# A change to a kernel

A Trainium2 kernel in raw Bass. Each change is traced through the code before it is run; then its result is given, and at the end why.

## The kernel

This version passes the check below. Parts that the changes do not touch are left out, as marked.

~~~python
from contextlib import ExitStack
import concourse.bass as bass
from concourse import mybir
F32 = mybir.dt.float32
F32R = mybir.dt.float32r
BF16 = mybir.dt.bfloat16
F16 = mybir.dt.float16
I32 = mybir.dt.int32
ALU = mybir.AluOpType
ACT = mybir.ActivationFunctionType
AX = mybir.AxisListType.X
MAGIC = 12582912.0
EPS = 1e-5
LOWEST = -3.4028234663852886e38
class Signal:
    def __init__(self, nc, ctx, name, order, step=1):
        self.sem = ctx.enter_context(nc.semaphore(name))
# ... lines 18 to 24 left out
def f32(ap):
    return ap.bitcast(F32)
def mm3(e, dst, lh, ll, rh, rl, start, stop):
    e.matmul(dst, ll, rh, start=start, stop=False)
    e.matmul(dst, lh, rl, start=False, stop=False)
    return e.matmul(dst, lh, rh, start=False, stop=stop)
# ... lines 31 to 52 left out
KS = [s for s in range(64) if s // 2 % 2 == 1]
VS = [s for s in range(64) if s // 2 % 2 == 0]
KV_BANKS = [0, 1, 2, 3, 6]
# ... lines 56 to 65 left out
W_ORDER = [("q", n) for n in range(8)]
# ... lines 67 to 81 left out
H_SCALE = 1024.0
UP_LOAD_AT = {(62, 0): 0, (62, 1): 1, (62, 2): 2, (62, 3): 3, (63, 0): 4, (63, 3): 5, (64, 0): 6, (64, 1): 7}
def build_in(nc, ctx, A, out):
    def alloc(stack, name, shape, dt=F32):
        return stack.enter_context(nc.sbuf_tensor(name, shape, dt))
# ... lines 87 to 93 stand in the diff
    x3_d = nc.dram_tensor("x3_scratch", [8, 128, 1024], F32, kind="Internal").ap()
    def bank(b):
        return ps[:, b, :]
    def pair(b):
        return fl(ps[:, b:b + 2, :])
    identf = alloc(ctx, "identf", [128, 128])
    sm = alloc(ctx, "sm", [128, 4, 20])
    scal = alloc(ctx, "scal", [128, 16])
    small = alloc(ctx, "small", [128, 176])
    vsc = alloc(ctx, "vsc", [128, 24])
    vso = alloc(ctx, "vso", [128, 16])
# ... lines 105 to 110 stand in the diff
    scan = alloc(ctx, "scan", [128, 7, 512])
    x_lo = alloc(ctx, "x_lo", [128, 4, 1024])
    one = ExitStack()
    raw = alloc(one, "raw", [128, 3, 1024])
    spare = alloc(one, "spare", [128, 2, 1024], F32R)
    x_hi = alloc(one, "x_hi", [128, 4, 1024])
    slots = alloc(one, "slots", [128, 8, 2, 1024], F32R)
    wh = alloc(one, "wh", [128, 2, 1024], F32R)
    wl = alloc(one, "wl", [128, 2, 1024], F32R)
    cosk = alloc(one, "cosk", [128, 1024])
    sink = alloc(one, "sink", [128, 1024])
    u_sb = alloc(one, "u_sb", [128, 2, 512])
    t_sb = alloc(one, "t_sb", [128, 512])
# ... lines 124 to 130 stand in the diff
    vhl_sb = alloc(kv, "vhl_sb", [128, 2, 2, 512], F16)
    kv.close()
    ts_sb = alloc(one, "ts_sb", [128, 2, 512], F32R)
    l0 = ExitStack()
    identb = alloc(l0, "identb", [128, 128], BF16)
    onesb = alloc(l0, "onesb", [128, 128], F16)
# ... lines 137 to 144 left out
    two = ExitStack()
    xa = x_lo
    wqh = alloc(two, "wqh", [128, 3, 512], F16)
    alloc(two, "wqh_pad", [128, 1536], F16)
    wql = alloc(two, "wql", [128, 3, 512], F16)
    alloc(two, "wql_pad", [128, 1536], F16)
    araw = alloc(two, "araw", [128, 4, 512])
    hTb = alloc(two, "hTb", [128, 4, 2, 2, 128], F16)
# ... lines 153 to 164 stand in the diff
    hTc = alloc(two, "hTc", [128, 4, 2, 2, 128], F16)
    alloc(two, "hTc_pad", [128, 2048], F16)
    pT = alloc(two, "pT", [128, 2, 16, 512], F16)
    st = alloc(two, "st", [128, 4, 20])
    alloc(two, "pad4", [128, 432])
    hTa = alloc(two, "hTa", [128, 4, 2, 4, 128], F16)
    alloc(two, "hTa_pad", [128, 4096], F16)
# ... lines 172 to 174 left out
    ua = alloc(two, "ua", [128, 512])
# ... lines 176 to 232 left out
    def split_dst(key, hl):
        n = int(key[1:])
        if key[0] == "c":
            return slot(n, hl)
        return (wl if hl else wh)[:, n % 2, :]
# ... lines 238 to 250 left out
    def w_raw(n):
        r = W_SLOT[n]
        return araw[:, r, :] if r < 4 else araw2[:, r - 4, :]
# ... lines 254 to 305 left out
    heads = range(64)
    t_kv = signal("t_kv", [k for s in range(64) for k in ([(s, j) for j in range(7)] if s % 32 == 31 else []) + [s]])
# ... lines 308 to 313 stand in the diff
    t_fl = signal("t_fl", [(i, nh) for i in range(8) for nh in range(2)])
    t_q = signal("t_q", [(H, w) for H in range(64) for w in range(4)])
# ... lines 316 to 321 left out
    t_l3 = signal("t_l3", [(i, nh) for i in range(8) for nh in range(2)])
# ... lines 323 to 328 stand in the diff
    v_h = signal("v_h", LNS[:24])
# ... lines 330 to 332 left out
    v_bq = signal("v_bq", [f"x{n}" for n in range(16)])
# ... lines 334 to 341 stand in the diff
    v_x2 = signal("v_x2", [(i, nh) for i in range(8) for nh in range(2)])
    v_qr = signal("v_qr", heads)
    v_max = signal("v_max", range(256))
    v_nmax = signal("v_nmax", range(256))
# ... lines 346 to 355 left out
    v_lbz = signal("v_lbz", ["lbr"])
# ... lines 357 to 362 stand in the diff
    a_q = signal("a_q", range(16))
    a_a1T = signal("a_a1T", range(8))
# ... lines 365 to 370 left out
    a_exp = signal("a_exp", range(256))
# ... lines 372 to 381 left out
    p_klo = signal("p_klo", KS)
# ... lines 383 to 386 left out
    p_qlo = signal("p_qlo", heads)
    p_ws = signal("p_ws", range(len(W_ORDER)))
# ... lines 389 to 398 left out
    d_khl = [signal(f"d_khl{o}", [s for s in KS if s % 2 == o] + [("h", i) for i in range(8)], 16)
# ... lines 400 to 409 left out
    d_k = [signal(f"d_k{r}", [G for G in range(16) if G % 2 == r], 16) for r in range(2)]
    d_v = signal("d_v", range(16), 16)
    d_m = [signal(f"d_m{i}", range(2), 16) for i in range(4)]
# ... lines 413 to 419 left out
        elif key in LO_ON_DVE:
# ... lines 421 to 431 left out
    def sync_program(e):
# ... lines 433 to 437 left out
        def load(name, dst):
            e.dma_start(dst, A[name]).then_inc(d_const[name].sem, 16)
        def store(s):
            o = s % 2
# ... lines 442 to 448 stand in the diff
        for key in ("w0", "c0", "c1", "w1", "c2", "c3", "c4", "c5", "c6", "c7"):
            load_raw(key)
        e.dma_start(cosk[:, :], A["cosk"]).then_inc(d_tabk.sem, 16)
        e.dma_start(sink[:, :], A["sink"]).then_inc(d_tabk.sem, 16)
# ... lines 453 to 466 left out
        for group in steps():
# ... lines 468 to 501 left out
                e.dma_start(ctab[:, :], A["bias"]).then_inc(d_const["bias"].sem, 16)
# ... lines 503 to 518 left out
        for key in ("c22", "c23", "w32", "w33"):
# ... lines 520 to 523 left out
        def store_h(tile):
            b, i = tile // 4, tile % 4
            for j in range(2):
                e.wait_ge(v_klo.sem, v_klo[tile, j])
                e.dma_start(h_d[b, :, i, j, :, :], hst[:, j, :, :]).then_inc(d_khl[j].sem, 16)
        def load_w(key):
# ... lines 530 to 534 left out
            e.dma_start(w_raw(n), w_src(key)).then_inc(d_ar[W_SLOT[n]].sem, 16)
        def load_h(b, w):
            e.wait_ge(d_khl[w // 2].sem, d_khl[w // 2]["h", 4 * b + 3])
            e.dma_start(hT_part(w), h_d[b, :, :, w // 2, :, w % 2 * 256:w % 2 * 256 + 256].rearrange(
                "p i l (k t) -> p i l k t", k=2)).then_inc(d_h[w].sem, 16)
        def load_k(G):
# ... lines 541 to 547 stand in the diff
                    e.wait_ge(t_av.sem, t_av[4 * (G - 1) + 3])
                e.dma_start_transpose(vsb[:, :, :], v_d[G].rearrange("p a b -> p (a b)")).then_inc(d_v.sem, 16)
# ... lines 550 to 555 left out
        def load_mask(b, i):
            e.dma_start(mask[:, i, :], A["mask"][b * 4 + i]).then_inc(d_m[i].sem, 16)
# ... lines 558 to 562 left out
        def load_up(k):
# ... lines 564 to 567 left out
            elif k == 1:
                e.wait_ge(p_qlo.sem, p_qlo.last)
# ... lines 570 to 608 left out
        e.dma_start(cosq[:, :], A["cosq"]).then_inc(d_tabq.sem, 16)
        e.dma_start(sinq[:, :], A["sinq"]).then_inc(d_tabq.sem, 16)
# ... lines 611 to 682 left out
    def tensor_program(e):
        def kv_products(group):
            b = group[0] // 32
            for k, s in group_order(group):
                c = 8 * b + k
                if len(group) > 1 and s == group[0]:
                    e.wait_ge(a_hi.sem, a_hi[f"c{c}"])
                    lo_done(e, f"c{c}")
                n, half = s // 2, s % 2
                if k == 0 and half == 0:
                    e.wait_ge(a_hi.sem, a_hi[f"w{n}"])
                    lo_done(e, f"w{n}")
                if k == 0 and s >= 5:
                    if s - 5 in KS:
                        e.wait_ge(v_kr.sem, v_kr[s - 5])
                    else:
                        e.wait_ge(v_klo.sem, v_klo[s - 5])
                m = mm3(e, bank(KV_BANKS[s % 5]), wh[:, n % 2, k * 128:k * 128 + 128], wl[:, n % 2, k * 128:k * 128 + 128],
                        slot(c, 0)[:, half * 512:half * 512 + 512], slot(c, 1)[:, half * 512:half * 512 + 512],
# ... lines 702 to 709 stand in the diff
                e.wait_ge(a_a1T.sem, a_a1T[tile - 1])
            if tile == 4:
                e.wait_ge(v_l0.sem, v_l0[0, 6, 0])
            pb = bank(7).bitcast(BF16)
# ... lines 714 to 716 left out
        def sum_product(b):
# ... lines 718 to 720 left out
            else:
                e.wait_ge(v_l0.sem, v_l0[0, 7, 0])
            for nh in range(2):
                e.matmul(bank(4 + nh), onesb[:, :], sums()[:, nh * 512:nh * 512 + 512], start=True, stop=True).then_inc(
                    t_l0.sem, 1)
        def l0_product(b):
            e.wait_ge(a_a1T.sem, a_a1T[4 * b + 3])
            e.wait_ge(v_bq.sem, v_bq[f"x{8 * b + 7}"])
            for n in range(8):
# ... lines 730 to 732 left out
                elif n:
                    e.wait_ge(v_l0.sem, v_l0[b, n - 3, 0])
# ... lines 735 to 772 left out
        def router_end(b):
            e.wait_ge(v_rt.sem, v_rt[b, 2])
            if b == 0:
                e.wait_ge(v_ws.sem, v_ws["w", 0])
                e.wait_ge(d_router.sem, d_router.last)
                e.wait_ge(a_a1T.sem, a_a1T[7])
# ... lines 779 to 784 left out
        for group in steps():
            s = group[0]
            if s in L0_AT:
                l0_product(L0_AT[s])
# ... lines 789 to 794 stand in the diff
                ffn_turn(FFN_TURN_AT[s])
        square_sums("w")
        def lora_t(b):
            if b == 0:
                e.wait_ge(a_hi.sem, a_hi["w32"])
                e.wait_ge(v_lo.sem, v_lo["w32"])
                e.wait_ge(v_l0.sem, v_l0[1, 6, 0])
# ... lines 802 to 813 left out
        def ffn_half(tile, nh):
            if (tile, nh) == (2, 0):
                e.wait_ge(v_kr.sem, v_kr[63])
# ... lines 817 to 884 left out
        def q_part(H, w, bk=5):
# ... lines 886 to 901 left out
        def scores(n):
            H, i = n // 4, n % 4
            G, o = H // 4, H % 2
# ... lines 905 to 1066 left out
    def vector_program(e):
        def tt(dst, a, b, op):
            return e.tensor_tensor(dst, a, b, op)
        def split_lo(key):
            e.wait_ge(a_hi.sem, a_hi[key])
            tt(split_dst(key, 1), raw[:, RAW_SLOT[key], :], f32(split_dst(key, 0)), ALU.subtract).then_inc(v_lo.sem, 1)
        def rope(src, cos, sin, u, t):
# ... lines 1074 to 1079 stand in the diff
            e.bn_stats(c[:, 0:6], x[:, 0:512])
            e.bn_stats(c[:, 6:12], x[:, 512:1024]).then_inc(v_ln.sem, 1)
# ... lines 1082 to 1084 left out
            e.tensor_scalar(c[:, 14:15], c[:, 13:14], EPS, None, ALU.add).then_inc(v_ln.sem, 1)
            e.wait_ge(a_sqrt.sem, a_sqrt[n])
            e.reciprocal(c[:, 16:17], c[:, 15:16]).then_inc(v_ln.sem, 1)
# ... lines 1088 to 1090 left out
            e.tensor_scalar(c[:, 18:19], c[:, 17:18], -0.5, 1.5, ALU.mult, ALU.add).then_inc(v_ln.sem, 1)
# ... lines 1092 to 1094 left out
            elif key[0] == "h":
                e.tensor_scalar(c[:, 19:20], c[:, 18:19], c[:, 16:17], H_SCALE, ALU.mult, ALU.mult).then_inc(v_ln.sem, 1)
# ... lines 1097 to 1101 left out
        def kv_end(s):
            o = s % 2
            e.wait_ge(t_kv.sem, t_kv[s])
            if s not in KS:
                v_scale(s)
                return
            cs = slice(s % 2 * 512, s % 2 * 512 + 512)
            if s == KS[0]:
# ... lines 1110 to 1116 stand in the diff
            e.reduce_max(c[:, o:o + 1], bank(KV_BANKS[s % 5]), AX, apply_absolute_value=True).then_inc(v_sc.sem, 1)
            if o == 0:
                return
            e.wait_ge(v_sc.sem, v_sc[G, 1])
            e.tensor_scalar(c[:, 2:3], c[:, 0:1], c[:, 1:2], 2.0 ** -90, ALU.max, ALU.max).then_inc(v_sc.sem, 1)
            e.wait_ge(v_sc.sem, v_sc[G, 2])
            e.tensor_scalar(c[:, 3:4].bitcast(I32), c[:, 2:3].bitcast(I32), 0x7F800000, None,
                            ALU.bitwise_and).then_inc(v_sc.sem, 1)
            e.wait_ge(v_sc.sem, v_sc[G, 3])
            e.tensor_scalar(c[:, 4:5], c[:, 3:4], 2.0 ** -14, None, ALU.mult).then_inc(v_sc.sem, 1)
            e.wait_ge(v_sc.sem, v_sc[G, 4])
            e.tensor_scalar(vsc[:, G:G + 1], c[:, 4:5], 2.0 ** -15, None, ALU.mult).then_inc(v_sc.sem, 1)
            e.reciprocal(c[:, 5:6], c[:, 4:5]).then_inc(v_sc.sem, 1)
        def v_end(s):
            e.wait_ge(a_vh.sem, a_vh[s])
            e.scalar_tensor_tensor(out=vhl(s % 2, 1), in0=bank(KV_BANKS[s % 5]), scalar=vsc[:, 21:22], in1=vhl(s % 2, 0),
                                   op0=ALU.mult, op1=ALU.subtract).then_inc(v_klo.sem, 1)
# ... lines 1134 to 1138 left out
        def x_quantise(tile):
            h = temp(("x", tile))
            e.wait_ge(v_h.sem, v_h["x", tile])
            e.tensor_scalar(h, h, scal[:, 1:2], MAGIC, ALU.add, ALU.add).then_inc(v_q.sem, 1)
# ... lines 1143 to 1224 left out
        def lora_scale(b):
            e.wait_ge(t_lt.sem, t_lt[b])
            e.wait_ge(v_rt.sem, v_rt[b, 7])
            if b == 0:
                e.wait_ge(p_klo.sem, p_klo[62])
            e.tensor_scalar(u_sb[:, 0, :], bank(7), small[:, 37 + b:38 + b], None, ALU.mult).then_inc(v_ts.sem, 1)
            e.wait_ge(a_ts.sem, a_ts[b])
            tt(ts_sb[:, 1, :], u_sb[:, 0, :], f32(ts_sb[:, 0, :]), ALU.subtract).then_inc(v_tl.sem, 1)
        def ffn_add(tile):
            x = x_tile(tile)
            for nh in range(2):
# ... lines 1236 to 1239 left out
                tt(xs, bank(FFN_BANKS[tile][nh]), xs, ALU.add).then_inc(v_x2.sem, 1)
# ... lines 1241 to 1247 left out
        def h_lo(tile):
            for j in range(2):
                e.wait_ge(a_khi.sem, a_khi[tile, j])
# ... lines 1251 to 1261 stand in the diff
            e.reciprocal(sc[:, 12:12 + m], sc[:, 9:9 + m]).then_inc(v_ws.sem, 1)
            e.wait_ge(v_ws.sem, v_ws[what, first + 2])
# ... lines 1264 to 1274 stand in the diff
            tt(sc[:, 32:48], sc[:, 48:64], sc[:, 48:64], ALU.mult).then_inc(v_ws.sem, 1)
        def output_sums():
            e.wait_ge(t_rt.sem, t_rt["v"])
            e.tensor_reduce(sc[:, 0:1], ps[:, 7, 0:64], AX, ALU.add).then_inc(v_ws.sem, 1)
            e.tensor_reduce(sc[:, 1:3], ps[:, 7, 64:80].rearrange("p (a b) -> p a b", a=2), AX, ALU.add).then_inc(v_ws.sem, 1)
            bound(3, "v", 3)
        def output_scales():
            floor_roots(3, "v", 5)
            e.tensor_scalar(sc[:, 17:18], sc[:, 12:13], 2.0 ** 14, None, ALU.mult).then_inc(v_ws.sem, 1)
            e.tensor_scalar(sc[:, 20:22], sc[:, 13:15], 2.0 ** 13, None, ALU.mult).then_inc(v_ws.sem, 1)
            e.tensor_scalar(sc[:, 30:32], sc[:, 10:12], sc[:, 9:10], 2.0 ** -27, ALU.mult, ALU.mult).then_inc(v_ws.sem, 1)
            e.wait_ge(v_ws.sem, v_ws["v", 9])
            for b in range(2):
                m = e.tensor_scalar(vso[:, 8 * b:8 * b + 8], vsc[:, 8 * b:8 * b + 8], sc[:, 20 + b:21 + b], None, ALU.mult)
            m.then_inc(v_ws.sem, 1)
        e.memset(twos[:, :], 2.0)
        for key in SPLIT_ORDER[:10]:
# ... lines 1292 to 1298 left out
        tt(scal[:, 8:9], scal[:, 0:1], scal[:, 2:3], ALU.mult).then_inc(v_scal.sem, 1)
        e.wait_ge(v_scal.sem, v_scal[0])
        e.tensor_scalar(scal[:, 9:10], scal[:, 6:7], scal[:, 7:8], 1024.0, ALU.mult, ALU.mult).then_inc(v_scal.sem, 1)
        e.wait_ge(v_scal.sem, v_scal[1])
        for group in steps():
# ... lines 1304 to 1312 left out
                    split_lo(f"c{c}")
            if len(group) > 1:
# ... lines 1315 to 1323 stand in the diff
                kv_end(s)
                split_lo("c9")
            elif s == 31:
                split_lo("w17")
                split_lo("c10")
                kv_end(s)
                split_lo("c11")
            elif s == 63:
                kv_end(s)
            elif s == 62:
                kv_end(s)
                split_lo("c17")
                split_lo("c18")
            else:
# ... lines 1338 to 1343 stand in the diff
                    split_lo("c16")
# ... lines 1345 to 1407 left out
        def q_end(H, bk=5):
            e.wait_ge(t_q.sem, t_q[H, 3])
# ... lines 1410 to 1418 stand in the diff
        def scores_max(n):
            H, i = n // 4, n % 4
# ... lines 1421 to 1431 stand in the diff
            e.wait_ge(a_exp.sem, a_exp[n])
            e.reciprocal(c[:, 12 + i:13 + i], c[:, 8 + i:9 + i]).then_inc(v_rs.sem, 1)
            e.wait_ge(v_rs.sem, v_rs[n, 0])
            e.tensor_scalar(c[:, 16 + i:17 + i], c[:, 12 + i:13 + i], 32768.0, None, ALU.mult).then_inc(v_rs.sem, 1)
        def p_lo(n):
            i, r = n % 4, n % 3
            e.wait_ge(a_ph.sem, a_ph[n])
            e.scalar_tensor_tensor(out=pp[:, r, 1024:2048], in0=psb[:, r, :], scalar=st[:, n // 4 % 4, 16 + i:17 + i],
                                   in1=pp[:, r, 0:1024], op0=ALU.mult, op1=ALU.subtract).then_inc(v_pl.sem, 1)
        def o_lo(H):
            e.wait_ge(a_o.sem, a_o[H])
            e.scalar_tensor_tensor(out=osb[:, H % 3, 1, :], in0=bank(4), scalar=vso[:, H // 4:H // 4 + 1],
                                   in1=osb[:, H % 3, 0, :], op0=ALU.mult, op1=ALU.subtract).then_inc(v_olo.sem, 1)
        def wo_add(q, i):
# ... lines 1446 to 1452 left out
            e.scalar_tensor_tensor(out=xs, in0=bank(6 + i % 2), scalar=sc[:, 30 + (q - 2) // 32:31 + (q - 2) // 32], in1=xs,
                                   op0=ALU.mult, op1=ALU.add).then_inc(v_xa.sem, 1)
# ... lines 1455 to 1540 left out
        for i in range(8):
# ... lines 1542 to 1546 left out
            tt(zts[32:64, sl, :], ps[32:64, 6, 0:128], f32(zts[32:64, sl, :]), ALU.subtract).then_inc(v_zl.sem, 1)
# ... lines 1548 to 1551 left out
            for nh in range(2):
# ... lines 1553 to 1555 left out
                tt(y[:, sl, nh * 512:nh * 512 + 512], bank(bks[nh]), x3[:, i % 3, nh * 512:nh * 512 + 512],
                   ALU.add).then_inc(v_y.sem, 1)
    def scalar_program(e):
        def split_hi(key):
            n, r = int(key[1:]), RAW_SLOT[key]
# ... lines 1561 to 1567 stand in the diff
            o = s % 2
            if s in KS:
                e.wait_ge(p_ku.sem, p_ku[s])
                if s > 3:
                    e.wait_ge(d_khl[o].sem, d_khl[o][s - 4])
                e.copy(khl[:, o, 0, :], u_sb[:, o, :]).then_inc(a_khi.sem, 1)
            elif o == 1:
                e.wait_ge(v_sc.sem, v_sc[s // 4, 6])
                for r in (s - 1, s):
                    if r > 3:
                        e.wait_ge(d_vhl[r % 2].sem, d_vhl[r % 2][r - 4])
                    e.activation(vhl(r % 2, 0), bank(KV_BANKS[r % 5]), ACT.Copy, scale=vsc[:, 21:22]).then_inc(a_vh.sem, 1)
        def root(key):
# ... lines 1581 to 1584 left out
        def row_sum(tile):
# ... lines 1586 to 1588 left out
            e.activation(a_sb[:, tile % 2, :], temp(("x", tile)), ACT.Identity, bias=scal[:, 10:11],
                         accum_out=small[:, tile:tile + 1]).then_inc(a_rs.sem, 1)
# ... lines 1591 to 1597 left out
        def a_end(tile):
# ... lines 1599 to 1602 left out
            e.copy(a1T[:, :, i * 128:i * 128 + 128],
                   bank(7).bitcast(BF16).rearrange("p (k t) -> p k t", k=8)).then_inc(a_a1T.sem, 1)
# ... lines 1605 to 1612 left out
        def router_exp(b):
            e.wait_ge(v_rt.sem, v_rt[b, 5])
            e.activation(small[:, 24:32], small[:, 16:24], ACT.Exp, bias=small[:, 33:34],
                         accum_out=small[:, 34:35]).then_inc(a_rt.sem, 1)
        def lora_hi(b):
# ... lines 1618 to 1623 left out
            e.copy(ts_sb[:, 0, :], u_sb[:, 0, :]).then_inc(a_ts.sem, 1)
        def h_hi(tile):
            e.wait_ge(t_htr.sem, t_htr["h", tile])
            for j in range(2):
                e.wait_ge(d_khl[j].sem, d_khl[j][("h", tile - 1) if tile else 62 + j])
                e.copy(hst[:, j, 0, :], bank(4 + j)).then_inc(a_khi.sem, 1)
# ... lines 1630 to 1637 stand in the diff
                for c in range(12, 16):
                    split_hi(f"c{c}")
# ... lines 1640 to 1645 stand in the diff
                split_hi("c17")
                split_hi("c18")
            elif s == 31:
                split_hi("w17")
                split_hi("c10")
                split_hi("c11")
            elif s == 63:
# ... lines 1653 to 1658 stand in the diff
                row_sum(X_QUANTISE_AT[s - 1])
            if s in C_QUANTISE_AT:
                c_scale(C_QUANTISE_AT[s])
            for r in group:
                kv_end(r)
# ... lines 1664 to 1758 left out
        def q_hi(H):
# ... lines 1760 to 1762 left out
            e.copy(qsb[:, H % 2, 0, :], ua[:, :]).then_inc(a_qhi.sem, 1)
        def exp(n):
            H, i = n // 4, n % 4
# ... lines 1766 to 1772 stand in the diff
            if n > 2:
                e.wait_ge(d_pt[(n - 3) % 4].sem, d_pt[(n - 3) % 4][(n - 3) // 4])
            e.activation(pp[:, r, 0:1024], psb[:, r, :], ACT.Copy, scale=st[:, n // 4 % 4, 16 + i:17 + i]).then_inc(a_ph.sem, 1)
        def o_hi(H):
# ... lines 1777 to 1780 left out
            e.activation(osb[:, H % 3, 0, :], bank(4), ACT.Copy, scale=vso[:, H // 4:H // 4 + 1]).then_inc(a_o.sem, 1)
# ... lines 1782 to 1849 left out
        for i in range(8):
# ... lines 1851 to 1856 left out
            e.copy(zts[:, i % 2, :], ps[:, 6, 0:128]).then_inc(a_z.sem, 1)
            if 1 <= i < 7:
                gate_copy(i + 1)
    def gpsimd_program(e):
        def split_lo(key):
            e.wait_ge(a_hi.sem, a_hi[key])
            e.tensor_tensor(split_dst(key, 1), raw[:, RAW_SLOT[key], :], f32(split_dst(key, 0)),
                            ALU.subtract).then_inc(p_lo.sem, 1)
        def kv_end(s):
            if s not in KS:
                return
            u = u_sb[:, s % 2, :]
# ... lines 1869 to 1875 stand in the diff
                e.wait_ge(v_l0.sem, v_l0[0, 7, 0])
            if n % 8 > 1:
                e.wait_ge(p_cs.sem, p_cs[n - 1])
            e.tensor_tensor(sums(), bq[:, 0, :] if n % 8 == 1 else sums(), bq[:, n % 8, :], ALU.add).then_inc(p_cs.sem, 1)
        def bias(tile):
            x = x_tile(tile)
            e.wait_ge(v_h.sem, v_h["f", tile])
            if tile == 0:
                e.wait_ge(d_const["bias"].sem, 16)
            e.tensor_tensor(x, x, ctab[:, :], ALU.add).then_inc(p_xb.sem, 1)
        for group in steps():
            for s in group:
# ... lines 1888 to 1892 left out
                if s in BIAS_AT:
                    bias(BIAS_AT[s])
        bias(4)
        bias(5)
        def scale_w(n):
            if n < len(W_ORDER):
# ... lines 1899 to 1908 stand in the diff
            e.wait_ge(a_whi.sem, a_whi[n])
            e.tensor_tensor(w_dst(key, 1), w_raw(n), w_dst(key, 0), ALU.subtract).then_inc(p_wlo.sem, 1)
        def q_lo(H):
# ... lines 1912 to 1918 stand in the diff
        for n in range(4):
# ... lines 1920 to 1925 left out
        for p in range(66):
            for w in range(4):
                if (p == 0 and w < 2) or 1 <= p <= 60 or (61 <= p <= 63 and w < 2):
                    split_w(next(splits))
                if UP_AT.get((p, w)) in p_up.value:
                    k = UP_AT[p, w]
                    e.wait_ge(a_up.sem, a_up[k])
                    e.tensor_tensor(up(k, 1), raw3(k), f32(up(k, 0)), ALU.subtract).then_inc(p_up.sem, 1)
# ... lines 1934 to 1937 left out
            if p == 63:
# ... lines 1939 to 1941 left out
                e.tensor_tensor(ag[:, :, 1, :], ag_raw[:, :].rearrange("p (k m) -> p k m", k=8), f32(ag[:, :, 0, :]),
                                ALU.subtract).then_inc(p_ag.sem, 1)
            if p == 64:
                e.wait_ge(a_lb.sem, a_lb["lb"])
                e.wait_ge(p_up.sem, p_up.last)
                e.tensor_tensor(lbs[64:96, :], lbr[64:96, :], f32(lbs[64:96, :]), ALU.subtract).then_inc(p_lb.sem, 1)
# ... lines 1948 to 1953 left out
def kernel(**inp):
# ... lines 1955 to 1961 left out
    ctx = f["ctx_4096"]
# ... lines 1963 to 1966 left out
    inv = (np.float32(1.0) / (np.float64(10000.0) ** (np.arange(0, 128, 2, dtype=np.float32) / np.float32(128)))
           .astype(np.float32)).astype(np.float32)
    ang = (np.arange(1024, dtype=np.float32)[None, :] * inv[:, None]).astype(np.float32)
    cos, sin = np.cos(ang.astype(np.float64)), np.sin(ang.astype(np.float64))
# ... lines 1971 to 1978 stand in the diff
    onehot[np.arange(128), np.arange(128) // 16] = 1
    rb = np.concatenate([np.tile(f["L0_ffn_router_b"][None, :], (128, 1)), onehot], 1)
    eb = np.concatenate([np.tile(f["L1_ffn_expert_bias"][None, :], (128, 1)), np.ones((128, 4), np.float32)], 1)
    arrays = {
        "identf": np.eye(128, dtype=np.float32),
        "identb": np.eye(128).astype(ml_dtypes.bfloat16),
# ... lines 1985 to 1989 left out
        "scal": np.tile(scal[None, :], (128, 1)),
# ... lines 1991 to 1994 left out
        "bias": np.tile(f["L0_ffn_b"][None, :], (128, 1)),
# ... lines 1996 to 1999 left out
        "up": f["L1_ffn_W_up"].T.reshape(8, 128, 1024),
# ... lines 2001 to 2007 stand in the diff
    o = nc.dram_tensor("out_0", (8, 128, 1024), F32, kind="ExternalOutput").ap()
# ... lines 2009 to 2011 left out
~~~

## The check

Each version is built for the chip and then run in the instruction-level simulator with its race detector on. The run must end, and the outputs must be finite and agree with the reference within bounds. A version can fail by a data race, a semaphore race, a deadlock, NaN or inf, wrong values, a read of memory that it has not written, or a refusal by the build. The simulator fills memory that was never written with NaN and refuses most reads of bytes that still belong to an earlier tile.

## Change 1, to the kernel above

~~~diff
--- before.py
+++ after.py
@@ -87,7 +87,7 @@
     def signal(name, order, step=1):
         return Signal(nc, ctx, name, list(order), step)
     ps = ctx.enter_context(nc.psum_tensor("ps", [128, 8, 512], F32))
-    k_d = nc.dram_tensor("k_scratch", [16, 128, 2, 1024], F32, kind="Internal").ap()
+    k_d = nc.dram_tensor("k_scratch", [16, 128, 2, 1024], F16, kind="Internal").ap()
     v_d = nc.dram_tensor("v_scratch", [16, 128, 2, 1024], F16, kind="Internal").ap()
     h_d = nc.dram_tensor("h_scratch", [2, 128, 4, 2, 2, 512], F16, kind="Internal").ap()
     x2_d = nc.dram_tensor("x2_scratch", [8, 128, 1024], F32, kind="Internal").ap()
@@ -105,6 +105,9 @@
     twos = alloc(ctx, "twos", [128, 128])
     squares = alloc(ctx, "squares", [128, 128])
     sc = alloc(ctx, "sc", [128, 64])
+    ksq = alloc(ctx, "ksq", [128, 24])
+    kst = alloc(ctx, "kst", [128, 40])
+    ksc = alloc(ctx, "ksc", [128, 16])
     more = ExitStack()
     araw2 = alloc(more, "araw2", [128, 4, 512])
     more.close()
@@ -124,7 +127,9 @@
     staged = ExitStack()
     hst = alloc(staged, "hst", [128, 2, 2, 512], F16)
     staged.close()
-    khl = alloc(one, "khl", [128, 2, 2, 512], F32R)
+    khl = alloc(one, "khl", [128, 2, 2, 512], F16)
+    junk = alloc(one, "junk", [128, 1024], BF16)
+    alloc(one, "junk_pad", [128, 1024], F16)
     ctab = alloc(one, "ctab", [128, 1024])
     tmp = alloc(one, "tmp", [128, 3, 1024])
     kv = ExitStack()
@@ -153,12 +158,14 @@
     alloc(two, "hTb_pad", [128, 2048], F16)
     woh = alloc(two, "woh", [128, 2, 2, 512], F16)
     alloc(two, "woh_pad", [128, 2048], F16)
-    ksb = alloc(two, "ksb", [128, 2, 2, 1024], F32R)
+    ksb = alloc(two, "ksb", [128, 2, 2, 1024], F16)
+    alloc(two, "ksb_pad", [128, 4096], F16)
     mask = alloc(two, "mask", [128, 4, 1024])
     cosq = alloc(two, "cosq", [128, 512])
     sinq = alloc(two, "sinq", [128, 512])
     psb = alloc(two, "psb", [128, 3, 1024])
-    qsb = alloc(two, "qsb", [128, 2, 2, 512], F32R)
+    qsb = alloc(two, "qsb", [128, 2, 2, 512], F16)
+    alloc(two, "qsb_pad", [128, 2048], F16)
     pp = alloc(two, "pp", [128, 3, 2048], F16)
     osb = alloc(two, "osb", [128, 3, 2, 512], F16)
     alloc(two, "osb_pad", [128, 3072], F16)
@@ -308,6 +315,7 @@
     t_atr = signal("t_atr", range(8))
     t_l0 = signal("t_l0", [k for b in range(2) for k in [(b, "c", 0), (b, "c", 1)] + [(b, n) for n in range(8)]])
     t_htr = signal("t_htr", [("f", i) for i in range(8)] + h_tiles)
+    t_kc = signal("t_kc", [*range(8), ("c", 1)])
     t_rt = signal("t_rt", ["w", 0, 1, "v"])
     t_lt = signal("t_lt", range(2))
     t_fm = signal("t_fm", [(i, nh) for i in range(8) for nh in range(2)])
@@ -323,6 +331,9 @@
     v_lo = signal("v_lo", LO_ON_DVE)
     v_scal = signal("v_scal", range(2))
     v_kr = signal("v_kr", KS)
+    v_kc = signal("v_kc", [("c", 0, j) for j in range(6)] + [(g, j) for g in range(8) for j in range(5)]
+                  + [("c", 1, j) for j in range(6)] + ["ksc"])
+    v_m = signal("v_m", [(b, i) for b in range(2) for i in range(4)])
     v_sc = signal("v_sc", [(G, j) for G in range(16) for j in range(7)])
     v_klo = signal("v_klo", VS + [(i, j) for i in range(8) for j in range(2)])
     v_ln = signal("v_ln", [(n, j) for n in range(32) for j in range(7)])
@@ -334,8 +345,7 @@
     v_ctab = signal("v_ctab", [(b, nh) for b in range(2) for nh in range(2)])
     v_l0 = signal("v_l0", [(b, n, j) for b in range(2) for n in range(8) for j in range(2)])
     v_h2 = signal("v_h2", range(8))
-    v_ws = signal("v_ws", [("w", j) for j in range(7)] + [("v", j) for j in range(2)] + ["cosq", "sinq"]
-                  + [("v", j) for j in range(2, 12)])
+    v_ws = signal("v_ws", [("w", j) for j in range(11)] + [("v", j) for j in range(12)])
     v_rt = signal("v_rt", [(b, j) for b in range(2) for j in range(8)])
     v_ts = signal("v_ts", range(2))
     v_tl = signal("v_tl", range(2))
@@ -357,6 +367,7 @@
     v_zz = signal("v_zz", ["zs"])
     a_hi = signal("a_hi", SPLIT_ORDER)
     a_vh = signal("a_vh", VS)
+    a_kq = signal("a_kq", [("c", c) for c in range(8)] + [*range(8)] + [("c", c) for c in range(8, 16)])
     a_khi = signal("a_khi", KS + [(i, j) for i in range(8) for j in range(2)])
     a_sqrt = signal("a_sqrt", range(32))
     a_rs = signal("a_rs", range(8))
@@ -442,7 +453,7 @@
             dst = (k_d if s in KS else v_d)[s // 32 * 8 + s % 32 // 4, :, :, o * 512:o * 512 + 512]
             if s in KS:
                 e.wait_ge(p_klo.sem, p_klo[s])
-                e.dma_start(dst, f32(khl[:, o, :, :])).then_inc(d_khl[o].sem, 16)
+                e.dma_start(dst, khl[:, o, :, :]).then_inc(d_khl[o].sem, 16)
             else:
                 e.wait_ge(v_klo.sem, v_klo[s])
                 e.dma_start(dst, vhl_sb[:, o, :, :]).then_inc(d_vhl[o].sem, 16)
@@ -541,7 +552,7 @@
             if G < 16:
                 if G > 1:
                     e.wait_ge(t_s.sem, t_s[16 * (G - 2) + 15])
-                e.dma_start(f32(ksb[:, G % 2, :, :]), k_d[G]).then_inc(d_k[G % 2].sem, 16)
+                e.dma_start(ksb[:, G % 2, :, :], k_d[G]).then_inc(d_k[G % 2].sem, 16)
         def load_v(G):
             if G < 16:
                 if G > 0:
@@ -702,8 +713,32 @@
                         k == 0, k == 7)
                 if k == 7 or s % 32 == 31:
                     m.then_inc(t_kv.sem, 1)
+        def key_squares(key):
+            if key == ("c", 0):
+                e.wait_ge(v_scal.sem, v_scal[0])
+            if key in (3, 4, 5):
+                e.wait_ge(a_a1T.sem, a_a1T[key - 3])
+            if key == 6:
+                e.wait_ge(v_l0.sem, v_l0[0, 6, 0])
+            if key == ("c", 1):
+                e.wait_ge(a_a1T.sem, a_a1T[4])
+            if key in range(8):
+                e.wait_ge(a_kq.sem, a_kq[key])
+                if key:
+                    e.wait_ge(v_kc.sem, v_kc[key - 1, 0])
+                e.matmul(ps[:, 7, key:key + 1], twos[:, :], ksq[:, 16 + key:17 + key], start=True, stop=True).then_inc(t_kc.sem, 1)
+            else:
+                c = 8 * key[1]
+                e.wait_ge(a_kq.sem, a_kq["c", c + 7])
+                m = e.matmul(ps[:, 7, 16 + c:24 + c], twos[:, :], ksq[:, c:c + 8], start=True, stop=True)
+                if c:
+                    m.then_inc(t_kc.sem, 1)
         def a_turn(tile):
             e.wait_ge(a_rs.sem, a_rs[tile])
+            if tile < 5:
+                e.wait_ge(v_kc.sem, v_kc[(2, 3, 4, 5, 7)[tile], 0])
+            elif tile == 5:
+                e.wait_ge(v_kc.sem, v_kc["c", 1, 0])
             if tile == 0:
                 e.wait_ge(d_const["identb"].sem, 16)
             else:
@@ -789,6 +824,12 @@
             if s in SUM_AT:
                 sum_product(SUM_AT[s])
             kv_products(group)
+            if len(group) > 1:
+                key_squares(("c", s // 32))
+            if s == 0:
+                key_squares(0)
+            elif s < 32 and s % 4 == 1:
+                key_squares(s // 4)
             if s in A_TURN_AT:
                 a_turn(A_TURN_AT[s])
             if s in FFN_TURN_AT:
@@ -1074,6 +1115,45 @@
             tt(u, src, cos, ALU.mult)
             tt(t[0:64], src[64:128], sin[64:128], ALU.mult)
             return tt(t[64:128], src[0:64], sin[0:64], ALU.mult)
+        def scaled_rope(src, scale, cos, sin, u, t):
+            e.scalar_tensor_tensor(out=u, in0=src, scalar=scale, in1=cos, op0=ALU.mult, op1=ALU.mult)
+            e.scalar_tensor_tensor(out=t[0:64], in0=src[64:128], scalar=scale[64:128], in1=sin[64:128], op0=ALU.mult,
+                                   op1=ALU.mult)
+            return e.scalar_tensor_tensor(out=t[64:128], in0=src[0:64], scalar=scale[0:64], in1=sin[0:64], op0=ALU.mult,
+                                          op1=ALU.mult)
+        def half_exponents(dst, src):
+            return e.tensor_scalar(dst.bitcast(I32), src.bitcast(I32), 0x7F000000, 1, ALU.bitwise_and, ALU.logical_shift_right)
+        def context_scale(b):
+            c, f = kst[:, 24 + b:25 + b], kst[:, 26 + b:27 + b]
+            e.wait_ge(t_kc.sem, t_kc[("c", 1) if b else 0])
+            e.tensor_reduce(c, ps[:, 7, 16 + 8 * b:24 + 8 * b], AX, ALU.add).then_inc(v_kc.sem, 1)
+            e.wait_ge(v_kc.sem, v_kc["c", b, 0])
+            e.tensor_scalar(c, c, 2.0 ** -60, 2.0 ** 60, ALU.max, ALU.min).then_inc(v_kc.sem, 1)
+            e.wait_ge(v_kc.sem, v_kc["c", b, 1])
+            half_exponents(c, c).then_inc(v_kc.sem, 1)
+            e.wait_ge(v_kc.sem, v_kc["c", b, 2])
+            e.tensor_scalar(c, c, 2.0 ** 63, None, ALU.mult).then_inc(v_kc.sem, 1)
+            e.wait_ge(v_kc.sem, v_kc["c", b, 3])
+            e.reciprocal(f, c).then_inc(v_kc.sem, 1)
+            e.wait_ge(v_kc.sem, v_kc["c", b, 4])
+            e.tensor_scalar(f, f, 2.0 ** 12, None, ALU.mult).then_inc(v_kc.sem, 1)
+            e.wait_ge(v_kc.sem, v_kc["c", b, 5])
+            if b:
+                e.tensor_scalar(ksc[:, 8:16], kst[:, 16:24], f, None, ALU.mult).then_inc(v_kc.sem, 1)
+                e.wait_ge(v_kc.sem, v_kc["ksc"])
+        def key_scale(g):
+            f, r = kst[:, 8 + g:9 + g], kst[:, 16 + g:17 + g]
+            e.wait_ge(t_kc.sem, t_kc[g])
+            e.tensor_scalar(kst[:, g:g + 1], ps[:, 7, g:g + 1], 2.0 ** -60, 2.0 ** 60, ALU.max, ALU.min).then_inc(v_kc.sem, 1)
+            e.wait_ge(v_kc.sem, v_kc[g, 0])
+            half_exponents(f, kst[:, g:g + 1]).then_inc(v_kc.sem, 1)
+            e.wait_ge(v_kc.sem, v_kc[g, 1])
+            e.tensor_scalar(f, f, 2.0 ** 63, None, ALU.mult).then_inc(v_kc.sem, 1)
+            e.wait_ge(v_kc.sem, v_kc[g, 2])
+            e.reciprocal(r, f).then_inc(v_kc.sem, 1)
+            e.wait_ge(v_kc.sem, v_kc[g, 3])
+            e.tensor_scalar(ksc[:, g:g + 1], r, kst[:, 26:27], None, ALU.mult).then_inc(v_kc.sem, 1)
+            e.wait_ge(v_kc.sem, v_kc[g, 4])
         def layernorm(key, x, dst):
             n = LN_AT[key]
             c = sm[:, n % 4, :]
@@ -1110,7 +1190,8 @@
                 e.wait_ge(d_tabk.sem, d_tabk.last)
             else:
                 e.wait_ge(p_ku.sem, p_ku[KS[KS.index(s) - 1]])
-            rope(bank(KV_BANKS[s % 5]), cosk[:, cs], sink[:, cs], u_sb[:, o, :], t_sb[:, :]).then_inc(v_kr.sem, 1)
+            scaled_rope(bank(KV_BANKS[s % 5]), ksc[:, s // 4:s // 4 + 1], cosk[:, cs], sink[:, cs], u_sb[:, o, :],
+                        t_sb[:, :]).then_inc(v_kr.sem, 1)
         def v_scale(s):
             G, o = s // 4, s % 2
             c = vsc[:, 16:24]
@@ -1251,11 +1332,10 @@
                 tt(hst[:, j, 1, :], bank(4 + j), hst[:, j, 0, :], ALU.subtract).then_inc(v_klo.sem, 1)
         def bound(m, what, first):
             e.wait_ge(v_ws.sem, v_ws[what, first])
-            e.tensor_scalar(sc[:, 3:3 + m], sc[:, 0:m], 2.0 ** -100, 2.0 ** 100, ALU.max, ALU.min).then_inc(v_ws.sem, 1)
+            e.tensor_scalar(sc[:, 3:3 + m], sc[:, 0:m], 2.0 ** -60, 2.0 ** 60, ALU.max, ALU.min).then_inc(v_ws.sem, 1)
         def floor_roots(m, what, first):
             e.wait_ge(v_ws.sem, v_ws[what, first - 1])
-            e.tensor_scalar(sc[:, 6:6 + m].bitcast(I32), sc[:, 3:3 + m].bitcast(I32), 0x7F000000, 1, ALU.bitwise_and,
-                            ALU.logical_shift_right).then_inc(v_ws.sem, 1)
+            half_exponents(sc[:, 6:6 + m], sc[:, 3:3 + m]).then_inc(v_ws.sem, 1)
             e.wait_ge(v_ws.sem, v_ws[what, first])
             e.tensor_scalar(sc[:, 9:9 + m], sc[:, 6:6 + m], 2.0 ** 63, None, ALU.mult).then_inc(v_ws.sem, 1)
             e.wait_ge(v_ws.sem, v_ws[what, first + 1])
@@ -1264,11 +1344,18 @@
         def query_sums():
             e.wait_ge(t_rt.sem, t_rt["w"])
             e.tensor_reduce(sc[:, 0:1], ps[:, 7, 0:64], AX, ALU.add).then_inc(v_ws.sem, 1)
-            bound(1, "w", 0)
+            e.tensor_reduce(sc[:, 1:2], kst[:, 0:8], AX, ALU.add).then_inc(v_ws.sem, 1)
+            bound(2, "w", 1)
         def query_scale():
-            floor_roots(1, "w", 2)
-            e.tensor_scalar(sc[:, 16:17], sc[:, 12:13], 2.0 ** 14, None, ALU.mult).then_inc(v_ws.sem, 1)
-            e.tensor_scalar(sc[:, 18:19], sc[:, 9:10], 2.0 ** -14 / H_SCALE, None, ALU.mult).then_inc(v_ws.sem, 1)
+            floor_roots(2, "w", 3)
+            e.tensor_scalar(sc[:, 16:17], sc[:, 12:13], sc[:, 13:14], 2.0 ** 14, ALU.mult, ALU.mult).then_inc(v_ws.sem, 1)
+            e.tensor_scalar(sc[:, 18:19], sc[:, 9:10], sc[:, 10:11], 2.0 ** -24, ALU.mult, ALU.mult).then_inc(v_ws.sem, 1)
+            e.wait_ge(v_ws.sem, v_ws["w", 7])
+            e.tensor_scalar(kst[:, 28:36], kst[:, 8:16], sc[:, 16:17], None, ALU.mult).then_inc(v_ws.sem, 1)
+            e.wait_ge(v_ws.sem, v_ws["w", 8])
+            e.tensor_scalar(sc[:, 22:24], kst[:, 24:26], sc[:, 18:19], None, ALU.mult).then_inc(v_ws.sem, 1)
+            e.wait_ge(v_ws.sem, v_ws["w", 9])
+            e.reciprocal(kst[:, 36:38], sc[:, 22:24]).then_inc(v_ws.sem, 1)
         def value_squares():
             e.tensor_scalar(sc[:, 48:64], vsc[:, 0:16], 2.0 ** 29, None, ALU.mult).then_inc(v_ws.sem, 1)
             e.wait_ge(v_ws.sem, v_ws["v", 0])
@@ -1315,9 +1402,12 @@
                 split_lo("w2" if s == 0 else "w18")
                 kv_end(s)
                 kv_end(s + 1)
-                kv_end(s + 2)
                 v_end(s)
                 v_end(s + 1)
+                context_scale(s // 32)
+                if s == 0:
+                    key_scale(0)
+                kv_end(s + 2)
                 split_lo("w3" if s == 0 else "w19")
                 kv_end(s + 3)
             elif s == 30:
@@ -1338,6 +1428,8 @@
                 if s % 4 == 3:
                     split_lo(f"w{s // 2 + 2}")
                 kv_end(s)
+                if s < 32 and s % 4 == 1:
+                    key_scale(s // 4)
                 if s == 29:
                     split_lo("c8")
                 if s == 50:
@@ -1410,9 +1502,6 @@
             if H == 0:
                 e.wait_ge(d_tabq.sem, d_tabq.last)
                 e.wait_ge(t_fl.sem, t_fl.last)
-                e.tensor_scalar(cosq[:, :], cosq[:, :], sc[:, 18:19], None, ALU.mult).then_inc(v_ws.sem, 1)
-                e.tensor_scalar(sinq[:, :], sinq[:, :], sc[:, 18:19], None, ALU.mult).then_inc(v_ws.sem, 1)
-                e.wait_ge(v_ws.sem, v_ws["sinq"])
             else:
                 e.wait_ge(p_qlo.sem, p_qlo[H - 1])
             rope(bank(bk), cosq[:, :], sinq[:, :], ua[:, :], ta[:, :]).then_inc(v_qr.sem, 1)
@@ -1421,11 +1510,15 @@
             c = st[:, H % 4, :]
             e.wait_ge(t_s.sem, t_s[n])
             if H % 32 == 0:
-                e.wait_ge(d_m[i].sem, d_m[i][H // 32])
+                b = H // 32
+                e.wait_ge(d_m[i].sem, d_m[i][b])
+                e.tensor_scalar(mask[:, i, :], mask[:, i, :], kst[:, 36 + b:37 + b], LOWEST, ALU.mult, ALU.max).then_inc(v_m.sem, 1)
+                e.wait_ge(v_m.sem, v_m[b, i])
             e.tensor_tensor_reduce(out=psb[:, n % 3, :], in0=pair(n % 2 * 2), in1=mask[:, i, :], scale=1.0, scalar=LOWEST,
                                    op0=ALU.add, op1=ALU.max, accum_out=c[:, i:i + 1]).then_inc(v_max.sem, 1)
             e.wait_ge(v_max.sem, v_max[n])
-            e.tensor_scalar(c[:, 4 + i:5 + i], c[:, i:i + 1], -1.0, None, ALU.mult).then_inc(v_nmax.sem, 1)
+            e.tensor_scalar(c[:, 4 + i:5 + i], c[:, i:i + 1], sc[:, 22 + H // 32:23 + H // 32], -1.0, ALU.mult,
+                            ALU.mult).then_inc(v_nmax.sem, 1)
         def row_scale(n):
             i = n % 4
             c = st[:, n // 4 % 4, :]
@@ -1561,7 +1654,10 @@
             e.wait_ge(d_raw[r].sem, d_raw[r][key])
             if key[0] == "w" and n > 1:
                 e.wait_ge(t_kv.sem, t_kv[2 * (n - 2) + 1])
+            if key[0] == "w" and n % 2 and 1 < n < 18:
+                e.wait_ge(a_kq.sem, a_kq[(n - 3) // 2])
             if key[0] == "c" and n > 8:
+                e.wait_ge(a_kq.sem, a_kq["c", n - 9])
                 e.wait_ge(t_kv.sem, t_kv[(31, n - 9) if n < 16 else 31 if n == 16 else (63, n - 17)])
             e.copy(split_dst(key, 0), raw[:, r, :]).then_inc(a_hi.sem, 1)
         def kv_end(s):
@@ -1630,8 +1726,20 @@
         def square(n):
             e.wait_ge(d_scan[n].sem, d_scan[n]["s", n])
             e.activation(scan[:, n % 7, :], scan[:, n % 7, :], ACT.Square, accum_out=squares[:, n:n + 1]).then_inc(a_sq.sem, 1)
+        def key_square(key):
+            n = 2 * key + 1 if key in range(8) else key[1]
+            name, at = (f"w{n}", 16 + key) if key in range(8) else (f"c{n}", n)
+            e.wait_ge(a_hi.sem, a_hi[name])
+            if key != ("c", 0):
+                e.wait_ge(a_kq.sem, a_kq[key] - 1)
+            e.activation(junk[:, :], f32(split_dst(name, 0)), ACT.Square, accum_out=ksq[:, at:at + 1]).then_inc(a_kq.sem, 1)
         for key in SPLIT_ORDER[:10]:
             split_hi(key)
+            if key in ("c5", "c6", "c7"):
+                key_square(("c", int(key[1:]) - 5))
+        for c in range(3, 8):
+            key_square(("c", c))
+        key_square(0)
         for group in steps():
             s = group[0]
             if s == 32:
@@ -1640,6 +1748,11 @@
             if len(group) > 1:
                 split_hi("w2" if s == 0 else "w18")
                 split_hi("w3" if s == 0 else "w19")
+                if s == 0:
+                    key_square(1)
+                else:
+                    for c in range(8, 16):
+                        key_square(("c", c))
             elif s == 30:
                 split_hi("c9")
             elif s == 62:
@@ -1653,6 +1766,8 @@
                 split_hi("c19")
             elif s % 2 and s < 61:
                 split_hi(f"w{s // 2 + 2}")
+                if s < 29 and s % 4 == 3:
+                    key_square(s // 4 + 1)
             if s in A_TURN_AT:
                 a_end(A_TURN_AT[s])
             if s - 1 in X_QUANTISE_AT:
@@ -1766,7 +1881,7 @@
             P = psb[:, n % 3, :]
             c = st[:, H % 4, :]
             e.wait_ge(v_nmax.sem, v_nmax[n])
-            e.activation(P, P, ACT.Exp, bias=c[:, 4 + i:5 + i], accum_out=c[:, 8 + i:9 + i]).then_inc(a_exp.sem, 1)
+            e.activation(P, P, ACT.Exp, bias=c[:, 4 + i:5 + i], scale=sc[:, 22 + H // 32:23 + H // 32], accum_out=c[:, 8 + i:9 + i]).then_inc(a_exp.sem, 1)
         def p_hi(n):
             i, r = n % 4, n % 3
             e.wait_ge(v_rs.sem, v_rs[n, 1])
@@ -1869,7 +1984,7 @@
             e.wait_ge(v_kr.sem, v_kr[s])
             e.tensor_tensor(u, u, t_sb[:, :], ALU.add).then_inc(p_ku.sem, 1)
             e.wait_ge(a_khi.sem, a_khi[s])
-            e.tensor_tensor(khl[:, s % 2, 1, :], u, f32(khl[:, s % 2, 0, :]), ALU.subtract).then_inc(p_klo.sem, 1)
+            e.tensor_tensor(khl[:, s % 2, 1, :], u, khl[:, s % 2, 0, :], ALU.subtract).then_inc(p_klo.sem, 1)
         def sum_up(n):
             e.wait_ge(v_bq.sem, v_bq[f"x{n}"])
             if n == 9:
@@ -1899,10 +2014,12 @@
                 wo, r = W_ORDER[n][0] == "o", W_SLOT[n]
                 e.wait_ge(d_ar[r].sem, d_ar[r][n])
                 if n == 0:
-                    e.wait_ge(v_ws.sem, v_ws["w", 5])
+                    e.wait_ge(v_ws.sem, v_ws["w", 9])
                 if wo and n < 12:
                     e.wait_ge(v_ws.sem, v_ws["v", 8])
-                e.tensor_scalar(w_raw(n), w_raw(n), sc[:, 16 + wo:17 + wo], None, ALU.mult).then_inc(p_ws.sem, 1)
+                G = W_ORDER[n][1] // 8 % 8
+                scale = sc[:, 17:18] if wo else kst[:, 28 + G:29 + G]
+                e.tensor_scalar(w_raw(n), w_raw(n), scale, None, ALU.mult).then_inc(p_ws.sem, 1)
         def split_w(key):
             n = W_AT[key]
             scale_w(n + 1)
@@ -1912,7 +2029,7 @@
             e.wait_ge(v_qr.sem, v_qr[H])
             e.tensor_tensor(ua[:, :], ua[:, :], ta[:, :], ALU.add).then_inc(p_qu.sem, 1)
             e.wait_ge(a_qhi.sem, a_qhi[H])
-            e.tensor_tensor(qsb[:, H % 2, 1, :], ua[:, :], f32(qsb[:, H % 2, 0, :]), ALU.subtract).then_inc(p_qlo.sem, 1)
+            e.tensor_tensor(qsb[:, H % 2, 1, :], ua[:, :], qsb[:, H % 2, 0, :], ALU.subtract).then_inc(p_qlo.sem, 1)
         bias(6)
         scale_w(0)
         bias(7)
@@ -1971,8 +2088,8 @@
     root = float(np.sqrt(np.float32(128.0)))
     cosk = np.concatenate([cos, cos], 0).astype(np.float32)
     sink = np.concatenate([sin, -sin], 0).astype(np.float32)
-    cosq = (np.concatenate([cos, cos], 0)[:, :512] / root).astype(np.float32)
-    sinq = (np.concatenate([sin, -sin], 0)[:, :512] / root).astype(np.float32)
+    cosq = (np.concatenate([cos, cos], 0)[:, :512] / root * 2.0 ** -12).astype(np.float32)
+    sinq = (np.concatenate([sin, -sin], 0)[:, :512] / root * 2.0 ** -12).astype(np.float32)
     scal = np.concatenate([f[n].reshape(1) for n in
                            ("L0_xattn_x1_scale", "L0_xattn_x1_zp", "L0_xattn_x2_scale", "L0_xattn_x2_zp")])
     onehot = np.zeros((128, 8), np.float32)
@@ -2001,7 +2118,7 @@
         "ag": rows(np.concatenate([f["L1_ffn_lora_A"].reshape(32, 1024).T, f["L1_ffn_gate_w"].T], 1), 36),
         "lb": np.tile(f["L1_ffn_lora_B"].transpose(0, 2, 1).reshape(32, 1024), (3, 1)),
     }
-    nc = bacc.Bacc("TRN2", target_bir_lowering=False, num_devices=1, dynamic_dma_scratch_size=512)
+    nc = bacc.Bacc("TRN2", target_bir_lowering=False, num_devices=1, dynamic_dma_scratch_size=256)
     arrays = {"in_" + k: c(v) for k, v in arrays.items()}
     aps = {k[3:]: nc.dram_tensor(k, v.shape, mybir.dt.from_np(v.dtype), kind="ExternalInput").ap()
            for k, v in arrays.items()}
~~~

### Trace

1. Hunks in order.
- `k_d` becomes F16. `ksq`, `kst`, `ksc` are added to `ctx`.
- `khl`, `ksb`, `qsb` become F16 with pads, and `junk` is added.
- `t_kc`, `v_kc`, `v_m`, `a_kq` are added. `v_ws` is renumbered and loses cosq/sinq.
- Sync drops two f32 views.
- PE gains `key_squares` in bank 7, and `a_turn` gains waits.
- DVE gains `scaled_rope`, `context_scale`, `key_scale`, a longer `query_scale` and a scaled mask. `kv_end(s + 2)` moves.
- ACT gains `key_square`, waits in `split_hi`, and an exp scale operand.
- Pool scales each query weight piece by its group.
- Tables gain 2^-12, and DMA scratch goes from 512 to 256.

2. Space. `khl` falls from 8192 to 4096 B; `junk` 2048 + pad 2048 restores it. `ksb` 8192 + 8192 and `qsb` 4096 + 4096 equal the old sizes. New `ctx` bytes are 96 + 160 + 64 = 320, against 256 less scratch if that argument counts bytes per partition. The net is about +64 B; the total cannot be formed from the printed lines.

3. Overlay of `hst` and `khl`. Both start at one offset and now have the same shape and dtype, so `hst[:, j]` lies on `khl[:, j]`. `h_hi(0)` waits `d_khl[j]` at `62 + j`, which is that half's last store. It closes exactly. `junk` sits outside `hst`; its last write is in step 32.

4. `a_kq` order. ACT issues c0, c1, c2 after c5, c6, c7, then c3..c7, then key 0 (w1): values 1 to 9. Step 0 splits w3 and squares key 1. Step 7 splits w5 and squares key 2; step 27 splits w15 and squares key 7, value 16. Step 32 squares c8..c15, values 17 to 24. This matches the declaration. Overwrites: w3 waits `a_kq[0]`, w17 waits `a_kq[7]`, c9 waits c0, c17 waits c8. The repeated writes of `junk` are ordered by `a_kq[key] - 1`.

5. `v_kc` order. Step 0 gives ("c",0,0..5), then (0,0..4). Steps 5, 9, ..., 29 give g = 1..7. Step 32 gives ("c",1,0..5) and "ksc". The declaration agrees. On PE, `t_kc` follows 0, then 1..7 at s = 5..29, then ("c",1). The ("c",0) matmul has no increment, but key 0 follows it, and matmuls complete in program order per the Trainium skill's TensorE page, so `t_kc[0]` covers both.

6. Does step 0 form a cycle? DVE `context_scale(0)` waits `t_kc[0]`. PE needs `v_scal[0]`, given before the DVE loop, and `a_kq` 8 and 9, given before ACT's loop. ACT's w3 split waits `t_kv[3]`, issued before `key_squares`. DVE `v_end(0)` needs `a_vh[0]`, which ACT gives after w3 and `v_sc[0,6]`; `kv_end(1)` has already supplied the latter. ACT's later `kv_end(2)` waits on `p_ku[2]`, coming after DVE's moved `kv_end(2)`. No cycle.

7. Step 32: PE needs `a_a1T[4]` and `a_kq["c", 15]`. ACT squares c8..c15 after the w18 and w19 splits, whose `t_kv[33]` and `t_kv[35]` come from products already issued. `a_a1T[4]` requires tile 4's turn in an earlier step; `A_TURN_AT` is left out. Tile 4 waiting `v_kc[7, 0]` (step 29) and tile 5 waiting `v_kc["c", 1, 0]` fit turns on either side.

8. Bank 7 collisions. The Trainium skill's PSUM page forbids two engines in one bank and quadrant at once, so disjoint columns do not help. Key 1 waits `v_kc[0, 0]`, after DVE read columns 16:24 and 0. Tile 0 waits `v_kc[2, 0]`; key 3 waits `a_a1T[0]`; tile 1 waits `v_kc[3, 0]`; key 4 waits `a_a1T[1]`; tile 2 waits `v_kc[4, 0]`; key 5 waits `a_a1T[2]`; tile 3 waits `v_kc[5, 0]`. Key 6 waits `v_l0[0, 6, 0]`, the same wait tile 4 already uses for bank 7. Key 7 waits `v_kc[6, 0]`, and tile 4 waits `v_kc[7, 0]`. Each alternation is ordered. `start=True` clears only bits, and no column accumulates.

9. Could key 6 deadlock? DVE at step 25 blocks on `t_kc[6]`, while PE waits `v_l0[0, 6, 0]`. DVE must have done that work by step 24. The placement is left out, so this stays a residual risk.

10. Who writes `ksc` before it is read? `kv_end(2)` reads column 0 after `key_scale(0)` waits `v_kc[0, 4]`. `kv_end(6)` reads column 1, done at step 5. `kv_end(34)` reads column 8, after the wait on "ksc". `kst[:, 16:24]` is full by step 29.

11. `scaled_rope` operands: one PSUM input, with SBUF `scale` and `sin` on the same partitions 64:128 or 0:64. Only one tensor comes from PSUM, so this is legal. The bitwise pair with immediates is the old form.

12. `v_ws` count. Reduces w0, w1; bound w2; roots w3, w4, w5; then w6, w7, w8, w9, w10: eleven. Pool waits w9, covering `kst[:, 28:36]` at w8. "v" is v0, v1, then v2..v11: twelve. The mask's read of `kst[:, 36:38]` follows DVE's wait on `v_ws["v", 0]`, above w10. `sc[:, 22:24]` reaches ACT through `v_nmax`; `output_scales` writes 20:22 and 30:32, not 22:24.

13. Algebra. K carries 2^12/(f_g·c). Q carries f_g·2^14/(RW·RK)·2^10·2^-12. The product is 2^24/(RW·RK·c), and `sc[22 + b]` is RW·RK·c·2^-24. These are inverses. The f_g of group `W_ORDER[n][1] // 8 % 8` fits two 512-column pieces per head and four heads per group.

14. F16 range. With unit-like inputs K and Q stay far below 65504, with low halves well above the subnormal step. The mask gets 1/`sc22`, then `ALU.max` with LOWEST; row maxima are rescaled by `sc22` and -1, matching exp's scale. `v_m` orders the in-place mask write before its read.

15. K storage: khl F16 to `k_d` F16 to `ksb` F16, without a cast. Scores then multiply F16 by F16. The lines of `scores` are left out.

16. Weighing. No fault is established. Risks are the hidden step placements (steps 7 and 9) and the 64 B of growth. The riskiest new access is PE writing bank 7 at key 3 between the ACT and DVE reads, closed by `e.wait_ge(a_a1T.sem, a_a1T[key - 3])` and the `a_turn` wait on `v_kc`. The forecast is a pass.

Verdict before the run: it passes the check (chance of passing: 77 in 100).

### Result

The version passed the check.

## Why change 1 passed

A near version failed with a data race:

~~~text
PsumBankConflict: PSUM bank conflict (core 0): DVE READ(ps) and the earlier PE WRITE(ps) both use PSUM bank 7, partitions 0-31, and nothing orders them: the earlier instruction is PE instruction #123 and engine DVE is only synchronized with PE instructions through #97.
Prior Instruction I-2266 :  PE Matmult wait:S[a_kq]>=10 out=[dt.float32@ps_set+3585:[[4096, 128], [1, 1]]] in=[dt.float32@ksq_set+17:[[24, 128], [1, 1]], dt.float32@twos_set:[[128, 128], [1, 128]]] start_tensor_calc=True stop_tensor_calc=True tile_size=(128, 128) tile_position=(0, 0)  update:S[t_kc]++1
[cut]
~~~

From that version to this one:

~~~diff
--- before.py
+++ after.py
@@ -316,5 +316,5 @@
     t_l0 = signal("t_l0", [k for b in range(2) for k in [(b, "c", 0), (b, "c", 1)] + [(b, n) for n in range(8)]])
     t_htr = signal("t_htr", [("f", i) for i in range(8)] + h_tiles)
-    t_kc = signal("t_kc", [("c", 0), *range(8), ("c", 1)])
+    t_kc = signal("t_kc", [*range(8), ("c", 1)])
     t_rt = signal("t_rt", ["w", 0, 1, "v"])
     t_lt = signal("t_lt", range(2))
@@ -725,9 +725,13 @@
             if key in range(8):
                 e.wait_ge(a_kq.sem, a_kq[key])
+                if key:
+                    e.wait_ge(v_kc.sem, v_kc[key - 1, 0])
                 e.matmul(ps[:, 7, key:key + 1], twos[:, :], ksq[:, 16 + key:17 + key], start=True, stop=True).then_inc(t_kc.sem, 1)
             else:
                 c = 8 * key[1]
                 e.wait_ge(a_kq.sem, a_kq["c", c + 7])
-                e.matmul(ps[:, 7, 16 + c:24 + c], twos[:, :], ksq[:, c:c + 8], start=True, stop=True).then_inc(t_kc.sem, 1)
+                m = e.matmul(ps[:, 7, 16 + c:24 + c], twos[:, :], ksq[:, c:c + 8], start=True, stop=True)
+                if c:
+                    m.then_inc(t_kc.sem, 1)
         def a_turn(tile):
             e.wait_ge(a_rs.sem, a_rs[tile])
@@ -825,5 +829,5 @@
             if s == 0:
                 key_squares(0)
-            elif s < 32 and s % 4 == 0:
+            elif s < 32 and s % 4 == 1:
                 key_squares(s // 4)
             if s in A_TURN_AT:
@@ -1122,5 +1126,5 @@
         def context_scale(b):
             c, f = kst[:, 24 + b:25 + b], kst[:, 26 + b:27 + b]
-            e.wait_ge(t_kc.sem, t_kc["c", b])
+            e.wait_ge(t_kc.sem, t_kc[("c", 1) if b else 0])
             e.tensor_reduce(c, ps[:, 7, 16 + 8 * b:24 + 8 * b], AX, ALU.add).then_inc(v_kc.sem, 1)
             e.wait_ge(v_kc.sem, v_kc["c", b, 0])
~~~

The weak place is bank 7, now shared by PE's key sums and DVE's reads of them. The Trainium skill's PSUM page requires guarding per bank and quadrant across engines; disjoint columns do not help.

The near version failed there. Its PE write waits for `a_kq` at 10, reads `ksq_set+17` and writes `ps_set+3585`, which is 7·512 + 1. That is key 1's matmul into column 1. It waited only for ACT's square, so nothing ordered it after DVE's step 0 reads of bank 7, and in the run it was issued before such a read. The message does not name the DVE instruction; likely it is the reduce in `context_scale(0)`. Counted from 1, step 0's products are 4·8·3 = 96 matmuls, #97 is the ("c", 0) matmul that released the reduce, #98 is key 0's, and after step 4's 24 matmuls #123 is key 1's; `key_scale(0)` would be synchronized through #98.

`e.wait_ge(v_kc.sem, v_kc[key - 1, 0])` closes this. `v_kc[0, 0]` is incremented by DVE's read of column 0, and it follows the reduce's `v_kc["c", 0, 0]`.

Key 0's write needed its own order. The near version released the reduce at `t_kc["c", b]`, before key 0's matmul was known complete. Now only key 0 increments for the pair, and `t_kc[("c", 1) if b else 0]` makes the reduce wait for it. Matmuls complete in program order, so the ("c", 0) matmul is covered too. Later `a_turn` writes wait on `v_kc`.

On a chip. No chip run of this version is shown, and a pass in the simulator leaves that open.

The trace in hindsight. The forecast was right. Step 8 decided it, with step 5's point that `t_kc[0]` covers both first matmuls. Step 8 does not list key 2, whose printed wait is `v_kc[1, 0]`. The message's `a_kq` at 10 for key 1 agrees with step 4's count: eight context squares, key 0 at 9, key 1 at 10. Steps 7 and 9 rested on the left-out `A_TURN_AT` and `v_l0` placement, step 2 on the meaning of the scratch argument, step 14 on an estimate of input sizes, step 15 on the left-out `scores`. The pass settles the build's space, the absence of a deadlock in the simulator, and the values on the tested inputs.

To carry over. When small matmul results are added to a PSUM bank that another engine reads, list every write and read of that bank in order and find a completion wait for each change of engine, even where the columns are disjoint.
